# A change to a kernel

A Trainium2 kernel in raw Bass. Each change is traced through the code before it is run; then its result is given, and at the end why.

## The inputs

From the reference program:

~~~python
kernel_name = 'mk_conv_preact_d4_conv_nhwc96_e064d3'
~~~

The reference program's inputs, by name, type and shape:

~~~text
x: float32 [8, 64, 64, 96]
L0_conv_in_proj_w: float32 [384, 96]
L0_conv_conv_w: float32 [192, 1, 3, 3]
L0_conv_conv_b: float32 [192]
L0_conv_x_proj_w: float32 [4, 48, 192]
L0_conv_dt_proj_w: float32 [4, 192, 16]
L0_conv_dt_proj_b: float32 [4, 192]
L0_conv_A_logs: float32 [768, 16]
L0_conv_Ds: float32 [768]
L0_conv_ln_gamma: float32 [192]
L0_conv_ln_beta: float32 [192]
L0_conv_out_proj_w: float32 [96, 192]
L1_conv_in_proj_w: float32 [384, 96]
L1_conv_conv_w: float32 [192, 1, 3, 3]
L1_conv_conv_b: float32 [192]
L1_conv_x_proj_weight: float32 [4, 38, 192]
L1_conv_dt_projs_weight: float32 [4, 192, 6]
L1_conv_dt_projs_bias: float32 [4, 192]
L1_conv_A_logs: float32 [768, 16]
L1_conv_Ds: float32 [768]
L1_conv_out_norm_w: float32 [192]
L1_conv_out_norm_b: float32 [192]
L1_conv_out_proj_w: float32 [96, 192]
L2_conv_in_proj_w: float32 [384, 96]
L2_conv_conv_w: float32 [192, 1, 3, 3]
L2_conv_conv_b: float32 [192]
L2_conv_x_proj_w: float32 [4, 38, 192]
L2_conv_dt_projs_w: float32 [4, 192, 6]
L2_conv_dt_projs_b: float32 [4, 192]
L2_conv_A_logs: float32 [4, 192, 16]
L2_conv_Ds: float32 [4, 192]
L2_conv_ln_g: float32 [192]
L2_conv_ln_b: float32 [192]
L2_conv_out_proj_w: float32 [96, 192]
L3_conv_W_in: float32 [384, 96]
L3_conv_conv_w: float32 [192, 3]
L3_conv_conv_b: float32 [192]
L3_conv_W_x: float32 [38, 192]
L3_conv_W_dt: float32 [192, 6]
L3_conv_b_dt: float32 [192]
L3_conv_A_log: float32 [192, 16]
L3_conv_D: float32 [192]
L3_conv_W_out: float32 [96, 192]
~~~

## The kernel

This version passes the check below. Parts that the changes do not touch are left out, as marked.

~~~python
from contextlib import ExitStack
import numpy as np
import concourse.bass as bass
from concourse import mybir
F32 = mybir.dt.float32
BF16 = mybir.dt.bfloat16
ALU = mybir.AluOpType
ACT = mybir.ActivationFunctionType
P = 128
NBATCH, SIDE, DM = 8, 64, 96
L = SIDE * SIDE
DI = 2 * DM
NS = 16
RMAX = 16
PAIRS = NBATCH // 2
TILES = 3
BANK = 512
BANKS_L = L // BANK
ROWS_PER_BANK = BANK // SIDE
CH = 1024
HALVES = CH // BANK
NCH = L // CH
PAD = SIDE + 2
GN_EPS = LN_EPS = 1e-5
KINDS = ["cross", "snake", "cross", "causal"]
# ... lines 26 to 33 stand in the diff
    if kind != "snake":
        return [(slice(0, SIDE), natural[:, a:b, :])]
    lo, hi = SIDE - 1 - a, SIDE - 1 - b
    flipped = natural[:, lo:(hi if hi >= 0 else None):-1, 1::2]
    return [(slice(0, None, 2), natural[:, a:b, 0::2]), (slice(1, None, 2), flipped)]
def column_order(kind, image):
    if kind != "snake":
        return [(slice(0, SIDE), image.rearrange("p h w -> p w h"))]
    return [(slice(0, None, 2), image[:, 0::2, :].rearrange("p h w -> p w h")),
            (slice(1, None, 2), image[:, 1::2, ::-1].rearrange("p h w -> p w h"))]
def stage_semaphores(nc, ctx, names):
    return {n: ctx.enter_context(nc.semaphore(n)) for n in names.split()}
def clear(nc, sem):
    for s in sem.values():
        nc.sync.sem_clear(s)
    nc.all_engine_barrier()
def to_channels_stage(nc, T, x_in, x_t):
    names = ("tokens_in transposed copied tokens_used stored")
    blocks = L // P
    with ExitStack() as ctx:
        sem = stage_semaphores(nc, ctx, names)
        tokens = ctx.enter_context(nc.sbuf_tensor("tokens", [P, blocks, DM], F32))
        chan = ctx.enter_context(nc.sbuf_tensor("chan", [DM, L], F32))
        ps = ctx.enter_context(nc.psum_tensor("ps_t", [P, 2, BANK], F32))
        with nc.Block() as block:
            @block.sync
            def _(sp):
                with sp.Fori(0, NBATCH) as b:
# ... lines 62 to 67 left out
            def _(pe):
                pe.sem_inc(sem["tokens_used"], 1)
                with pe.Fori(0, NBATCH) as b:
                    pe.wait_ge(sem["tokens_in"], b * 16 + 16)
                    for c in range(BANKS_L):
                        pe.wait_ge(sem["copied"], b * BANKS_L + (c + 1))
                        for j in range(4):
                            mm = pe.transpose(ps[0:DM, c % 2, j * P:(j + 1) * P], tokens[:, 4 * c + j, :],
                                              T["ident"][:, :])
                            if j == 3:
                                mm.then_inc(sem["transposed"], 1)
                    pe.wait_ge(sem["transposed"], b * BANKS_L + BANKS_L)
                    pe.sem_inc(sem["tokens_used"], 1)
            @block.scalar
            def _(act):
                act.sem_inc(sem["copied"], 2)
                act.sem_inc(sem["stored"], 16)
# ... lines 85 to 91 left out
def setup_stage(nc, T, W, layers, neg_a):
    names = ("logs_in exp_done neg_done stored")
    with ExitStack() as ctx:
        sem = stage_semaphores(nc, ctx, names)
        cols = [DIRS[KINDS[n]] * TILES * NS for n in layers]
        logs = [ctx.enter_context(nc.sbuf_tensor(f"logs{n}", [P, c], F32)) for n, c in zip(layers, cols)]
        with nc.Block() as block:
            @block.sync
            def _(sp):
# ... lines 101 to 108 left out
            def _(act):
# ... lines 110 to 113 left out
            def _(dve):
# ... lines 115 to 118 left out
def expand_stage(nc, kind, T, W, x_t, useq, zgate):
    K = DIRS[kind]
# ... lines 121 to 127 left out
    with ExitStack() as ctx:
        sem = stage_semaphores(nc, ctx, names)
        def sb(name, shape, dt=F32):
            return ctx.enter_context(nc.sbuf_tensor(name + W["tag"], shape, dt))
# ... lines 132 to 142 left out
        ps = ctx.enter_context(nc.psum_tensor("ps_e" + W["tag"], [P, 4, BANK], F32))
# ... lines 144 to 151 left out
        with nc.Block() as block:
            @block.sync
            def _(sp):
# ... lines 155 to 178 left out
            def _(pe):
                pe.wait_ge(sem["w_in"], 48)
                with pe.Fori(0, PAIRS) as p:
# ... lines 182 to 189 left out
                    for t in range(TILES):
                        for which in range(2):
                            for c in range(BANKS_L):
                                cols = slice(c * BANK, (c + 1) * BANK)
                                pe.wait_ge(sem["ps_free"], p * PER + (m + 1))
                                o = which * DI
                                if t != 1:
                                    mm = pe.matmul(ps[:, m % 4, :], win[:, o:o + P], xn[:, t // 2, cols],
                                                   start=True, stop=True)
                                else:
                                    for b in range(2):
                                        mm = pe.matmul(ps[64 * b:64 * b + 64, m % 4, :], win[:, o + P:o + DI],
# ... lines 202 to 207 left out
            def _(act):
# ... lines 209 to 214 left out
                with act.Fori(0, PAIRS) as p:
# ... lines 216 to 222 left out
                    def take(t, which):
                        nonlocal m
                        for c in range(BANKS_L):
# ... lines 226 to 234 left out
                            else:
# ... lines 236 to 238 left out
                                dst = zb[:].rearrange("p (h w) -> p h w", w=SIDE)
# ... lines 240 to 242 left out
                                else:
                                    lo = SIDE - 1 - a
                                    hi = lo - ROWS_PER_BANK
# ... lines 246 to 253 left out
                    def first_sequence(t):
# ... lines 255 to 257 left out
                        dst = us[0][:].rearrange("p (h w) -> p h w", w=SIDE)
# ... lines 259 to 272 left out
            def _(dve):
# ... lines 274 to 278 left out
                with dve.Fori(0, PAIRS) as p:
# ... lines 280 to 290 left out
                    dve.tensor_tensor(dev[:], mv[:, :, 0], gmean[:], ALU.subtract).then_inc(sem["small"], 1)
                    dve.wait_ge(sem["small"], p * 5 + 2)
                    dve.tensor_tensor(dev[:], dev[:], dev[:], ALU.mult).then_inc(sem["small"], 1)
                    dve.wait_ge(sem["small"], p * 5 + 3)
                    dve.tensor_tensor(var[:], dev[:], mv[:, :, 1], ALU.add).then_inc(sem["centred"], 1)
                    dve.wait_ge(sem["group_ps"], p * 2 + 2)
                    dve.tensor_scalar(rstd[:], psg[0:DM, 2:4], GN_EPS, None, ALU.add).then_inc(sem["small"], 1)
# ... lines 298 to 300 left out
                    dve.scalar_tensor_tensor(out=nbias[:], in0=gmean[:], scalar=-1.0, in1=rstd[:], op0=ALU.mult,
                                             op1=ALU.mult).then_inc(sem["scale_ready"], 1)
                    for t in range(TILES):
# ... lines 304 to 306 left out
                        for tap in range(TAPS):
# ... lines 308 to 313 left out
                            if tap == 0:
                                dve.tensor_scalar(a, src, w, None, ALU.mult).then_inc(sem["conv_step"], 1)
                            else:
                                dve.wait_ge(sem["conv_step"], p * CONVS + (t * TAPS + tap))
                                dve.scalar_tensor_tensor(out=a, in0=src, scalar=w, in1=a, op0=ALU.mult,
                                                         op1=ALU.add).then_inc(sem["conv_step"], 1)
                        dve.wait_ge(sem["conv_step"], p * CONVS + (t + 1) * TAPS)
                        dve.sem_inc(sem["conv_free"], 1)
            @block.gpsimd
            def _(pool):
                if K == 1:
                    return
                with pool.Fori(0, PAIRS) as p:
                    for t in range(TILES):
                        pool.wait_ge(sem["silu_done"], p * TILES + (t + 3))
                        r = p * (TILES * (K - 1)) + t * (K - 1)
                        pool.wait_ge(sem["seq_out"], p * (16 * K * TILES) + 16 * K * (t + 1))
                        pool.sem_inc(sem["free_seen"], 1)
                        img = us[0][:].rearrange("p (h w) -> p h w", w=SIDE)
                        col = us[1][:].rearrange("p (w h) -> p w h", h=SIDE)
                        for rows, view in column_order(kind, img):
                            ins = pool.tensor_copy(col[:, :, rows], view)
                        ins.then_inc(sem["rotated"], 1)
                        pool.tensor_copy(us[2][:], us[0][:, ::-1]).then_inc(sem["rotated"], 1)
                        pool.wait_ge(sem["rotated"], r + 1)
                        pool.sem_inc(sem["free_seen"], 1)
                        pool.tensor_copy(us[3][:], us[1][:, ::-1]).then_inc(sem["rotated"], 1)
        clear(nc, sem)
def scan_stage(nc, kind, T, W, useq, neg_a, yseq):
    K = DIRS[kind]
# ... lines 344 to 397 stand in the diff
                def load(C, j):
                    sp.dma_start(u[j][:], useq[C].rearrange("t q l -> q t l")).then_inc(sem["x_full"], 16)
                    k = C // (PAIRS * NCH)
                    sp.dma_start(wx[j][:], W["wx"][k]).then_inc(sem["x_full"], 16)
                    sp.dma_start(wdt[j][:], W["wdt"][k]).then_inc(sem["x_full"], 16)
                    sp.dma_start(bdt[j][:], W["bdt"][k]).then_inc(sem["x_full"], 16)
# ... lines 404 to 410 stand in the diff
                load(0, 0)
                sp.dma_start(pick[:], W["pick"].bitcast(BF16)).then_inc(sem["pick_in"], 16)
                stack(0, 0)
# ... lines 414 to 420 stand in the diff
                                stack(C + 1, (q + 1) % 2)
                            sp.wait_ge(sem["y_copied"], C * TILES + (t + 2))
                            j = (q * TILES + t) % 2
                            sp.dma_start(yseq[C, t], ybuf[j][:]).then_inc(sem["y_even"] if j == 0 else sem["y_odd"], 16)
                sp.wait_ge(sem["y_even"], 8 * NC * TILES + 16)
                sp.wait_ge(sem["y_odd"], 8 * NC * TILES + 32)
                sp.wait_ge(sem["x_full"], 80 * (NC + 1))
# ... lines 428 to 699 stand in the diff
                    for e in events:
# ... lines 701 to 707 stand in the diff
    K = DIRS[kind]
    norm = kind != "causal"
    assert not (last and kind == "snake")
    names = ("w_in y_in y_used first_sum paired summed dsum x_in x_free gate_in0 gate_in1 centred_full "
             "squared var_full rooted inverted normed affine gated out_full out_free out_stored x_done "
             "x_stored")
    with ExitStack() as ctx:
        sem = stage_semaphores(nc, ctx, names)
        def sb(name, shape, dt=F32):
            return ctx.enter_context(nc.sbuf_tensor(name + W["tag"], shape, dt))
        yb = [sb(f"yb{k}", [P, L]) for k in range(K)]
        ub = sb("ub", [P, L])
        total = sb("total", [P, TILES, L])
        xr = sb("xr", [DM, 2, L])
# ... lines 722 to 726 left out
        zc = [sb(f"zc{j}", [P, TILES, BANK]) for j in range(2)]
        sq = sb("sq", [P, TILES, BANK])
        root = sb("root", [P, TILES, BANK])
        tn = sb("tn", [P, TILES, BANK])
        ob = sb("ob", [P, 2, 4, DM])
        cent = ctx.enter_context(nc.psum_tensor("cent" + W["tag"], [P, TILES, BANK], F32))
        varp = ctx.enter_context(nc.psum_tensor("varp" + W["tag"], [P, TILES, BANK], F32))
        outp = ctx.enter_context(nc.psum_tensor("outp" + W["tag"], [P, 2, BANK], F32))
        y_v = yseq.rearrange("(k p c) t q l -> k p c t q l", p=PAIRS, c=NCH)
        u_v = useq.rearrange("(k p c) t q l -> k p c t q l", p=PAIRS, c=NCH)
# ... lines 737 to 739 left out
        def store_tokens(sp, p, c):
            sp.wait_ge(sem["x_done"], p * NB + (c + 1))
            for b in range(2):
                sp.dma_start(out[p * 2 + b, c * BANK:(c + 1) * BANK, :].rearrange("(j q) d -> q j d", q=P),
                             ob[:, b]).then_inc(sem["out_stored"], 16)
        def residual(dve, p, c):
# ... lines 746 to 750 left out
            for b in range(2):
# ... lines 752 to 754 left out
                for cols, view in first_order(kind, img, (a, a + ROWS_PER_BANK)):
                    ins = dve.tensor_tensor(view, view, src[:, :, cols], ALU.add)
            ins.then_inc(sem["x_done"], 1)
        with nc.Block() as block:
            @block.sync
            def _(sp):
                for dst, name in ((wo, "wo"), (ds, "ds"), (lng, "lng"), (lnb, "lnb"), (centre_by, "centre"),
                                  (average_by, "average")):
                    sp.dma_start(dst[:], W[name]).then_inc(sem["w_in"], 16)
# ... lines 764 to 774 left out
                        sp.wait_ge(sem["gated"], p * NB + (c + 1))
# ... lines 776 to 791 left out
            def _(pe):
                def mix(dst, src_of, mats, ready_inc):
                    for d in range(TILES):
                        for n, s in enumerate(MATES[d]):
                            mm = pe.matmul(dst[:, d, :], mats[:, s, d, :], src_of(s), start=(n == 0),
# ... lines 797 to 801 left out
                def project(p, c):
                    pe.wait_ge(sem["gated"], p * NB + (c + 3))
# ... lines 804 to 807 left out
                    for b in range(2):
                        half = slice(64 * b, 64 * b + 64)
                        if not last:
                            pe.matmul(outp[0:DM, b, :], wo[:, 2 * b * DM:(2 * b + 1) * DM], tn[:, 2 * b, :],
                                      start=True, stop=False)
                            mm = pe.matmul(outp[0:DM, b, :], wo[half, DM:2 * DM], tn[half, 1, :],
                                           start=False, stop=True)
                        else:
                            for j in range(4):
# ... lines 817 to 821 left out
                                mm = pe.matmul(o, xr[:, b, c * BANK + j * P:c * BANK + (j + 1) * P],
# ... lines 823 to 841 left out
            def _(act):
# ... lines 843 to 850 left out
                            act.activation(root[:], varp[:], ACT.Sqrt, bias=T["eps"][:, 0:1]).then_inc(sem["rooted"], 1)
# ... lines 852 to 863 left out
            def _(dve):
# ... lines 865 to 874 left out
                with dve.Fori(0, PAIRS) as p:
                    dve.wait_ge(sem["gated"], p * NB + 2)
                    for t in range(TILES):
# ... lines 878 to 880 left out
                        def add(view, acc_view, i, done=False):
# ... lines 882 to 911 left out
            def _(pool):
                pool.sem_inc(sem["gated"], 2)
# ... lines 914 to 932 left out
                        pool.tensor_tensor(tn[:], src, zc[c % 2][:], ALU.mult).then_inc(sem["gated"], 1)
        clear(nc, sem)
def build(nc, args, out, layers=(0, 1, 2, 3)):
# ... lines 936 to 945 left out
    with ExitStack() as ctx:
        T = {}
        for name, shape, dt in (("ident", [P, P], F32), ("group", [DM, DM], F32),
                                ("eps", [P, 1], F32), ("zeros", [P, TILES * NS], F32)):
            T[name] = ctx.enter_context(nc.sbuf_tensor(f"t_{name}", shape, dt))
        loaded = ctx.enter_context(nc.semaphore("tables_in"))
        filled = ctx.enter_context(nc.semaphore("tables_filled"))
        with nc.Block() as block:
            @block.sync
            def _(sp):
# ... lines 956 to 959 left out
            def _(dve):
# ... lines 961 to 973 left out
def constants():
# ... lines 975 to 979 left out
    one = 0x3F80
    pick = np.zeros((3, 2, NS, TILES, NS, P), np.uint16)
# ... lines 982 to 992 left out
def layer_arrays(n, w):
    K = DIRS[KINDS[n]]
    xp, dt, db, al, dsk = w["xp"], w["dt"], w["db"], w["al"], w["ds"]
    R = dt.shape[2]
    wx = np.zeros((K, P, TILES, 96), np.float32)
    wdt = np.zeros((K, 32, TILES, P), np.float32)
# ... lines 999 to 1050 left out
~~~

## The check

Each version is built for the chip and then run in the instruction-level simulator with its race detector on. The run must end, and the outputs must be finite and agree with the reference within bounds. A version can fail by a data race, a semaphore race, a deadlock, NaN or inf, wrong values, a read of memory that it has not written, or a refusal by the build. The simulator fills memory that was never written with NaN and refuses most reads of bytes that still belong to an earlier tile.

## Change 1, to the kernel above

~~~diff
--- before.py
+++ after.py
@@ -26,8 +26,11 @@
 DIRS = {"cross": 4, "snake": 4, "causal": 1}
 STEPS = TILES * NS
 LAST_USE = (2, 1, 3)
-LAG, C_LAG = 4, 3
-XDBL_AFTER, DELTA_AFTER = 2, 6
+LAG, C_LAG, AHEAD, RING = 6, 4, 2, 3
+XDBL_AFTER = [(0, 11), (1, 1)]
+DELTA_AFTER = [(1, 7), (1, 12), (2, 3)]
+LOGS_AT = (2, 8)
+FINISH_AT = 10
 STORE_AT = 1
 def first_order(kind, natural, rows=(0, SIDE)):
     a, b = rows
@@ -344,54 +347,53 @@
     G = K * PAIRS
     NC = G * NCH
     BODY_CHUNKS = 2
-    BS = BODY_CHUNKS * STEPS
-    BT = BODY_CHUNKS * TILES
     events = []
     for q in range(BODY_CHUNKS):
         for t in range(TILES):
             for n in range(NS):
                 events.append(("step", q, t, n))
-                if t == TILES - 1 and n == XDBL_AFTER:
-                    events.append(("xdbl", q + 1, 0, 0))
-                if n == DELTA_AFTER:
-                    events.append(("delta", q + (t + 1) // TILES, (t + 1) % TILES, 0))
+                if (t, n) in XDBL_AFTER:
+                    events.append(("xdbl", q + 1, XDBL_AFTER.index((t, n)), 0))
+                if (t, n) in DELTA_AFTER:
+                    events.append(("delta", q + 1, DELTA_AFTER.index((t, n)), 0))
     NE = len(events)
+    EC = NE // BODY_CHUNKS
+    PRE = HALVES + TILES
+    step_at = [v for v, e in enumerate(events) if e[0] == "step"]
+    BS = len(step_at)
     def step_of(e):
         return e[1] * STEPS + e[2] * NS + e[3]
-    names = ("pick_in x_full b_full c_full b_multiplied c_copied decay_ready h_ready state_saved "
-             "state_zeroed gated reduced delta_full raw_ready clamped exp_ready log_ready softplus_step "
+    def projections_after(s):
+        return range(step_at[s] + 1, step_at[s + 1]) if s + 1 < len(step_at) else ()
+    def ahead(s, k, C0):
+        v = step_at[(s + k) % BS]
+        return events[v], C0 + BODY_CHUNKS * ((s + k) // BS), v
+    names = ("pick_in x_full slot_full c_full b_multiplied c_copied decay_ready h_ready state_saved "
+             "state_zeroed gated reduced raw_ready clamped exp_ready log_ready excess_step final_step "
              "delta_ready du_ready split_hi dts_ready rest_ready split_mid split_lo stacked y_copied "
              "y_even y_odd zeroed")
     with ExitStack() as ctx:
         sem = stage_semaphores(nc, ctx, names)
         def sb(name, shape, dt=F32):
             return ctx.enter_context(nc.sbuf_tensor(name + W["tag"], shape, dt))
+        def ring(name, n, shape=(P, CH), dt=F32):
+            return [sb(f"{name}{j}", list(shape), dt) for j in range(n)]
         pick = sb("pick", [96, TILES, NS, P], BF16)
-        u = [sb(f"u{j}", [P, TILES, CH]) for j in range(2)]
-        wx = [sb(f"wx{j}", [P, TILES, 96]) for j in range(2)]
-        wdt = [sb(f"wdt{j}", [32, TILES, P]) for j in range(2)]
-        bdt = [sb(f"bdt{j}", [P, TILES]) for j in range(2)]
-        na = [sb(f"na{j}", [P, TILES * NS]) for j in range(2)]
-        bc = [sb(f"bc{j}", [96, 2, CH], BF16) for j in range(2)]
+        u, wx, wdt = ring("u", 2, (P, TILES, CH)), ring("wx", 2, (P, TILES, 96)), ring("wdt", 2, (32, TILES, P))
+        bdt, na, bc = ring("bdt", 2, (P, TILES)), ring("na", 2, (P, TILES * NS)), ring("bc", 2, (96, 2, CH), BF16)
         hi, mid, lo = (sb(n, [64, CH], BF16) for n in ("hi", "mid", "lo"))
         rest = sb("rest", [64, CH])
-        dts = [sb(f"dts{j}", [32, CH]) for j in range(2)]
-        raw, clamp, ex, ln, one = (sb(n, [P, CH]) for n in ("raw", "clamp", "ex", "ln", "one"))
-        delta = [sb(f"delta{j}", [P, CH]) for j in range(2)]
-        du = [sb(f"du{j}", [P, CH]) for j in range(2)]
-        decay = [sb(f"decay{j}", [P, CH]) for j in range(2)]
-        dbu = [sb(f"dbu{j}", [P, CH]) for j in range(2)]
-        h = [sb(f"h{j}", [P, CH]) for j in range(3)]
-        csb = [sb(f"csb{j}", [P, CH]) for j in range(2)]
-        gh = [sb(f"gh{j}", [P, CH]) for j in range(2)]
+        dts = ring("dts", 2, (32, CH))
+        raw, ex, one = ring("raw", TILES), ring("ex", TILES), ring("one", TILES)
+        delta, du, ybuf = ring("delta", 2), ring("du", 2), ring("ybuf", 2)
+        decay, dbu, h, csb, gh = (ring(n, RING) for n in ("decay", "dbu", "h", "csb", "gh"))
         state = sb("state", [P, TILES * NS])
-        nothing = sb("nothing", [P, 1])
-        ybuf = [sb(f"ybuf{j}", [P, CH]) for j in range(2)]
         slot = [ctx.enter_context(nc.psum_tensor(f"slot{j}" + W["tag"], [P, CH], F32)) for j in range(2)]
         psc = ctx.enter_context(nc.psum_tensor("psc" + W["tag"], [P, CH], F32))
         psy = ctx.enter_context(nc.psum_tensor("psy" + W["tag"], [P, CH], F32))
-        def halves():
-            return [slice(a * BANK, (a + 1) * BANK) for a in range(HALVES)]
+        HALF = [slice(a * BANK, (a + 1) * BANK) for a in range(HALVES)]
+        def slot_of(v):
+            return slot[(v + PRE) % 2]
         with nc.Block() as block:
             @block.sync
             def _(sp):
@@ -404,7 +406,7 @@
                     sp.dma_start(na[j][:], neg_a[k]).then_inc(sem["x_full"], 16)
                 def stack(C, j):
                     for n, (part, ready) in enumerate([(hi, sem["split_hi"]), (mid, sem["split_mid"]), (lo, sem["split_lo"])]):
-                        sp.wait_ge(ready, C + 1)
+                        sp.wait_ge(ready, C * HALVES + HALVES)
                         for s in range(2):
                             sp.dma_start(bc[j][32 * n:32 * n + 32, s, :], part[32 * s:32 * s + 32, :])\
                                 .then_inc(sem["stacked"], 16)
@@ -414,7 +416,7 @@
                 with sp.Fori(0, NC // BODY_CHUNKS) as i:
                     for q in range(BODY_CHUNKS):
                         C = i * BODY_CHUNKS + q
-                        sp.wait_ge(sem["h_ready"], C * STEPS + 2)
+                        sp.wait_ge(sem["h_ready"], C * STEPS + RING)
                         load((C + 1) % NC, (q + 1) % 2)
                         for t in range(TILES):
                             if t == TILES - 1:
@@ -428,272 +430,280 @@
                 sp.wait_ge(sem["stacked"], 96 * (NC + 1))
             @block.tensor
             def _(pe):
-                def x_dbl(C, j, slot_j):
-                    pe.wait_ge(sem["x_full"], C * 80 + 80)
-                    for cols in halves():
-                        for t in range(TILES):
-                            mm = pe.matmul(slot[slot_j][0:96, cols], wx[j][:, t, :], u[j][:, t, cols],
-                                           start=(t == 0), stop=(t == TILES - 1))
-                    mm.then_inc(sem["b_full"], 1)
                 def wait_released(e, C0):
-                    kind_, q, t, n = e
-                    if kind_ == "step":
+                    what, q, t, n = e
+                    if what == "step":
                         pe.wait_ge(sem["b_multiplied"], C0 * STEPS + (step_of(e) + 1))
-                    elif kind_ == "delta":
+                    elif what == "delta":
                         pe.wait_ge(sem["raw_ready"], C0 * TILES + (q * TILES + t + 1))
                     else:
-                        pe.wait_ge(sem["dts_ready"], C0 + (q + 1))
-                        pe.wait_ge(sem["rest_ready"], C0 + (q + 1))
-                def issue(e, C0, v):
-                    kind_, q, t, n = e
-                    if kind_ == "xdbl":
-                        x_dbl(C0 + q, q % 2, v % 2)
-                    elif kind_ == "delta":
-                        pe.wait_ge(sem["dts_ready"], C0 + (q + 1))
-                        for cols in halves():
-                            mm = pe.matmul(slot[v % 2][:, cols], wdt[q % 2][:, t, :], dts[q % 2][:, cols],
+                        pe.wait_ge(sem["dts_ready"], C0 * HALVES + (q * HALVES + t + 1))
+                        pe.wait_ge(sem["rest_ready"], C0 * HALVES + (q * HALVES + t + 1))
+                def fill(e, C0, v):
+                    what, q, t, n = e
+                    dst = slot_of(v)
+                    if what == "xdbl":
+                        pe.wait_ge(sem["x_full"], C0 * 80 + 80 * (q + 1))
+                        for s in range(TILES):
+                            mm = pe.matmul(dst[0:96, HALF[t]], wx[q % 2][:, s, :], u[q % 2][:, s, HALF[t]],
+                                           start=(s == 0), stop=(s == TILES - 1))
+                    elif what == "delta":
+                        pe.wait_ge(sem["dts_ready"], C0 * HALVES + HALVES * (q + 1))
+                        for cols in HALF:
+                            mm = pe.matmul(dst[:, cols], wdt[q % 2][:, t, :], dts[q % 2][:, cols],
                                            start=True, stop=True)
-                        mm.then_inc(sem["b_full"], 1)
                     else:
                         if t == 0 and n == 0:
                             pe.wait_ge(sem["stacked"], C0 * 96 + 96 * (q + 1))
-                        for cols in halves():
-                            mm = pe.matmul(slot[v % 2][:, cols], pick[:, t, n, :], bc[q % 2][:, 0, cols],
+                        for cols in HALF:
+                            mm = pe.matmul(dst[:, cols], pick[:, t, n, :], bc[q % 2][:, 0, cols],
                                            start=True, stop=True)
-                        mm.then_inc(sem["b_full"], 1)
+                    mm.then_inc(sem["slot_full"], 1)
                 def broadcast_c(e, C0):
-                    kind_, q, t, n = e
-                    if kind_ != "step":
-                        return
+                    what, q, t, n = e
                     pe.wait_ge(sem["c_copied"], C0 * STEPS + (step_of(e) + 1))
-                    for cols in halves():
+                    for cols in HALF:
                         mm = pe.matmul(psc[:, cols], pick[:, t, n, :], bc[q % 2][:, 1, cols],
                                        start=True, stop=True)
                     mm.then_inc(sem["c_full"], 1)
                 def reduce(e, C0):
-                    kind_, q, t, n = e
-                    if kind_ != "step":
-                        return
-                    S = C0 * STEPS + step_of(e)
-                    pe.wait_ge(sem["gated"], S + 4)
+                    what, q, t, n = e
+                    s = step_of(e)
+                    pe.wait_ge(sem["gated"], C0 * STEPS + (s + 1 + RING))
                     if n == 0:
                         pe.wait_ge(sem["y_copied"], C0 * TILES + (q * TILES + t + 1))
-                    for cols in halves():
-                        mm = pe.matmul(psy[:, cols], T["ident"][:, :], gh[step_of(e) % 2][:, cols],
+                    for cols in HALF:
+                        mm = pe.matmul(psy[:, cols], T["ident"][:, :], gh[s % RING][:, cols],
                                        start=(n == 0), stop=(n == NS - 1), skip_group_check=True)
                     mm.then_inc(sem["reduced"], 1)
                 pe.wait_ge(sem["zeroed"], 1)
-                for cols in halves():
+                for cols in HALF:
                     mm = pe.matmul(psy[:, cols], T["ident"][:, :], gh[0][:, cols], start=True, stop=True)
-                mm.then_inc(sem["reduced"], 2)
-                issue(("xdbl", 0, 0, 0), 0, 0)
-                issue(("delta", 0, 0, 0), 0, 1)
+                mm.then_inc(sem["reduced"], RING)
+                pre = [("xdbl", 0, a, 0) for a in range(HALVES)] + [("delta", 0, t, 0) for t in range(TILES)]
+                first = pre + events[:LAG]
                 pe.wait_ge(sem["pick_in"], 16)
-                for v in range(LAG):
-                    if v < 2:
-                        wait_released([("xdbl", 0, 0, 0), ("delta", 0, 0, 0)][v], 0)
-                    else:
-                        wait_released(events[v - 2], 0)
-                    issue(events[v], 0, v)
-                    if v < C_LAG:
-                        broadcast_c(events[v], 0)
-                with pe.Fori(0, G * NCH // BODY_CHUNKS) as i:
+                for j, e in enumerate(first):
+                    if j >= 2:
+                        wait_released(first[j - 2], 0)
+                    fill(e, 0, j - PRE)
+                    if PRE <= j < PRE + C_LAG:
+                        broadcast_c(e, 0)
+                with pe.Fori(0, NC // BODY_CHUNKS) as i:
                     C0 = i * BODY_CHUNKS
-                    for v in range(NE):
-                        reduce(events[v], C0)
-                        w = v + C_LAG
-                        broadcast_c(events[w % NE], C0 + BODY_CHUNKS * (w // NE))
+                    for v, e in enumerate(events):
+                        if e[0] == "step":
+                            reduce(e, C0)
+                            c, Cc, _ = ahead(step_of(e), C_LAG, C0)
+                            broadcast_c(c, Cc)
                         w = v + LAG
-                        prev = events[(w - 2) % NE]
-                        wait_released(prev, C0 + BODY_CHUNKS * ((w - 2) // NE))
-                        issue(events[w % NE], C0 + BODY_CHUNKS * (w // NE), w)
+                        wait_released(events[(w - 2) % NE], C0 + BODY_CHUNKS * ((w - 2) // NE))
+                        fill(events[w % NE], C0 + BODY_CHUNKS * (w // NE), w)
             @block.vector
             def _(dve):
                 def multiply(e, C0, v):
-                    _, q, t, n = e
+                    what, q, t, n = e
                     s = step_of(e)
-                    S = C0 * STEPS + s
                     T_ = q * TILES + t
-                    dve.wait_ge(sem["b_full"], C0 * (NE // BODY_CHUNKS) + (v + 3))
+                    dve.wait_ge(sem["slot_full"], C0 * EC + (v + 1 + PRE))
                     if n == 0:
                         dve.wait_ge(sem["du_ready"], C0 * TILES + (T_ + 1))
-                    dve.wait_ge(sem["h_ready"], S + 1)
-                    dve.tensor_tensor(dbu[s % 2][:], du[T_ % 2][:], slot[v % 2][:], ALU.mult)\
+                    dve.wait_ge(sem["h_ready"], C0 * STEPS + (s + 1))
+                    dve.tensor_tensor(dbu[s % RING][:], du[T_ % 2][:], slot_of(v)[:], ALU.mult)\
                         .then_inc(sem["b_multiplied"], 1)
                 def scan(e, C0, g):
-                    _, q, t, n = e
+                    what, q, t, n = e
                     s = step_of(e)
-                    S = C0 * STEPS + s
-                    dve.wait_ge(sem["decay_ready"], S + 1)
-                    dve.wait_ge(sem["b_multiplied"], S + 1)
-                    dve.wait_ge(sem["gated"], S + 1)
-                    dve.wait_ge(sem["state_saved"], S + 1)
+                    S = C0 * STEPS
+                    dve.wait_ge(sem["decay_ready"], S + (s + 1))
+                    dve.wait_ge(sem["b_multiplied"], S + (s + 1))
+                    dve.wait_ge(sem["gated"], S + (s + 1))
+                    dve.wait_ge(sem["state_saved"], S + (s + 1))
                     if q == 0 and t == 0 and n == 0:
                         dve.wait_ge(sem["state_zeroed"], g + 1)
                     k = t * NS + n
-                    dve.tensor_tensor_scan(h[s % 3][:], decay[s % 2][:], dbu[s % 2][:], state[:, k:k + 1],
+                    dve.tensor_tensor_scan(h[s % RING][:], decay[s % RING][:], dbu[s % RING][:], state[:, k:k + 1],
                                            ALU.mult, ALU.add).then_inc(sem["h_ready"], 1)
-                def remainder(C, v):
-                    dve.wait_ge(sem["split_hi"], C + 1)
-                    dve.tensor_tensor(rest[:], slot[v % 2][0:64, :], hi[:], ALU.subtract).then_inc(sem["rest_ready"], 1)
-                def last_part(C):
-                    dve.wait_ge(sem["split_mid"], C + 1)
-                    dve.tensor_tensor(lo[:], rest[:], mid[:], ALU.subtract).then_inc(sem["split_lo"], 1)
-                def clamp_raw(TT):
+                def remainder(H0, a, v):
+                    dve.wait_ge(sem["split_hi"], H0 + 1)
+                    dve.tensor_tensor(rest[:, HALF[a]], slot_of(v)[0:64, HALF[a]], hi[:, HALF[a]], ALU.subtract)\
+                        .then_inc(sem["rest_ready"], 1)
+                def last_part(H0, a):
+                    dve.wait_ge(sem["split_mid"], H0 + 1)
+                    dve.tensor_tensor(lo[:, HALF[a]], rest[:, HALF[a]], mid[:, HALF[a]], ALU.subtract)\
+                        .then_inc(sem["split_lo"], 1)
+                def clamp(TT, t):
                     dve.wait_ge(sem["raw_ready"], TT + 1)
-                    dve.tensor_scalar(clamp[:], raw[:], 30.0, None, ALU.min).then_inc(sem["clamped"], 1)
+                    dve.tensor_scalar(ex[t][:], raw[t][:], 30.0, None, ALU.min).then_inc(sem["clamped"], 1)
+                def one_plus(TT, t):
+                    dve.wait_ge(sem["exp_ready"], TT + 1)
+                    dve.tensor_scalar(one[t][:], ex[t][:], 1.0, 1.0, ALU.min, ALU.add).then_inc(sem["excess_step"], 1)
+                def rounded(TT, t):
+                    dve.wait_ge(sem["excess_step"], TT * 2 + 1)
+                    dve.scalar_tensor_tensor(out=one[t][:], in0=one[t][:], scalar=1.0, in1=ex[t][:],
+                                             op0=ALU.subtract, op1=ALU.subtract).then_inc(sem["excess_step"], 1)
+                def log_corrected(TT, t):
+                    dve.wait_ge(sem["log_ready"], TT + 1)
+                    dve.wait_ge(sem["excess_step"], TT * 2 + 2)
+                    dve.scalar_tensor_tensor(out=one[t][:], in0=one[t][:], scalar=-1.2e-7, in1=ex[t][:],
+                                             op0=ALU.max, op1=ALU.subtract).then_inc(sem["final_step"], 1)
                 def softplus(TT, T_):
-                    dve.wait_ge(sem["exp_ready"], TT + 1)
-                    dve.tensor_scalar(one[:], ex[:], 1.0, 1.0, ALU.min, ALU.add).then_inc(sem["softplus_step"], 1)
-                    dve.wait_ge(sem["softplus_step"], TT * 3 + 1)
-                    dve.scalar_tensor_tensor(out=one[:], in0=one[:], scalar=1.0, in1=ex[:], op0=ALU.subtract,
-                                             op1=ALU.subtract).then_inc(sem["softplus_step"], 1)
-                    dve.wait_ge(sem["softplus_step"], TT * 3 + 2)
-                    dve.wait_ge(sem["log_ready"], TT + 1)
-                    dve.scalar_tensor_tensor(out=one[:], in0=one[:], scalar=-1.2e-7, in1=ln[:], op0=ALU.max,
-                                             op1=ALU.subtract).then_inc(sem["softplus_step"], 1)
-                    dve.wait_ge(sem["softplus_step"], TT * 3 + 3)
-                    dve.scalar_tensor_tensor(out=delta[T_ % 2][:], in0=one[:], scalar=-1.0, in1=raw[:],
+                    t = T_ % TILES
+                    dve.wait_ge(sem["final_step"], TT + 1)
+                    dve.scalar_tensor_tensor(out=delta[T_ % 2][:], in0=one[t][:], scalar=-1.0, in1=raw[t][:],
                                              op0=ALU.mult, op1=ALU.max).then_inc(sem["delta_ready"], 1)
-                dve.sem_inc(sem["h_ready"], 2)
+                dve.sem_inc(sem["h_ready"], RING)
                 dve.memset(gh[0][:], 0.0).then_inc(sem["zeroed"], 1)
-                remainder(0, 0)
-                last_part(0)
-                clamp_raw(0)
+                for a in range(HALVES):
+                    remainder(a, a, a - PRE)
+                    last_part(a, a)
+                for t in range(TILES):
+                    clamp(t, t)
+                    one_plus(t, t)
+                    rounded(t, t)
+                log_corrected(0, 0)
                 softplus(0, 0)
-                multiply(events[0], 0, 0)
+                for k in range(AHEAD):
+                    multiply(events[step_at[k]], 0, step_at[k])
                 per_g = NCH // BODY_CHUNKS
                 with dve.Fori(0, G) as g:
                     with dve.Fori(0, per_g) as half:
                         C0 = (g * per_g + half) * BODY_CHUNKS
-                        for v, e in enumerate(events):
-                            if e[0] == "xdbl":
-                                remainder(C0 + e[1], v)
-                                continue
-                            if e[0] == "delta":
-                                clamp_raw(C0 * TILES + (e[1] * TILES + e[2]))
-                                continue
-                            _, q, t, n = e
-                            w = v + 1
-                            while events[w % NE][0] != "step":
-                                w += 1
-                            multiply(events[w % NE], C0 + BODY_CHUNKS * (w // NE), w % NE)
+                        for s, v in enumerate(step_at):
+                            e = events[v]
+                            what, q, t, n = e
+                            multiply(*ahead(s, AHEAD, C0))
+                            for w in projections_after(s + AHEAD - 1):
+                                if events[w][0] == "xdbl":
+                                    remainder(C0 * HALVES + (events[w][1] * HALVES + events[w][2]), events[w][2], w)
                             scan(e, C0, g)
-                            if t == TILES - 1 and n == XDBL_AFTER + 2:
-                                last_part(C0 + (q + 1))
-                            if n == DELTA_AFTER + 3:
-                                T_ = q * TILES + t + 1
+                            for w in projections_after(s):
+                                if events[w][0] == "delta":
+                                    clamp(C0 * TILES + (events[w][1] * TILES + events[w][2]), events[w][2])
+                            for a in range(HALVES):
+                                if (t, n - 2) == XDBL_AFTER[a]:
+                                    last_part(C0 * HALVES + ((q + 1) * HALVES + a), a)
+                            for d in range(TILES):
+                                if (t, n - 2) == DELTA_AFTER[d]:
+                                    one_plus(C0 * TILES + ((q + 1) * TILES + d), d)
+                                if (t, n - 3) == DELTA_AFTER[d]:
+                                    rounded(C0 * TILES + ((q + 1) * TILES + d), d)
+                            T_ = q * TILES + t + 1
+                            if n == FINISH_AT:
+                                log_corrected(C0 * TILES + T_, T_ % TILES)
+                            if n == FINISH_AT + 1:
                                 softplus(C0 * TILES + T_, T_)
-                dve.wait_ge(sem["b_full"], NC // BODY_CHUNKS * NE + 2 + LAG - 1)
+                dve.wait_ge(sem["slot_full"], NC * EC + PRE + LAG - 1)
                 dve.sem_inc(sem["b_multiplied"], 1)
             @block.scalar
             def _(act):
-                def decay_of(e, C0):
-                    _, q, t, n = e
+                def decay_of(e, C0, v):
+                    what, q, t, n = e
                     s = step_of(e)
                     if n == 0:
                         act.wait_ge(sem["delta_ready"], C0 * TILES + (q * TILES + t + 1))
                     act.wait_ge(sem["h_ready"], C0 * STEPS + (s + 1))
                     k = t * NS + n
-                    act.activation(decay[s % 2][:], delta[(q * TILES + t) % 2][:], ACT.Exp,
+                    act.activation(decay[s % RING][:], delta[(q * TILES + t) % 2][:], ACT.Exp,
                                    scale=na[q % 2][:, k:k + 1]).then_inc(sem["decay_ready"], 1)
-                def copy_c(e, C0):
+                def copy_c(e, C0, v):
                     s = step_of(e)
-                    S = C0 * STEPS + s
-                    act.wait_ge(sem["c_full"], S + 1)
-                    act.wait_ge(sem["gated"], S + 2)
-                    act.copy(csb[s % 2][:], psc[:]).then_inc(sem["c_copied"], 1)
-                def save(e, C0):
-                    s = step_of(e)
-                    k = e[2] * NS + e[3]
-                    act.wait_ge(sem["h_ready"], C0 * STEPS + (s + 3))
-                    act.copy(state[:, k:k + 1], h[s % 3][:, CH - 1:CH]).then_inc(sem["state_saved"], 1)
-                def copy_projected(C, v, j):
-                    act.wait_ge(sem["b_full"], v)
-                    act.copy(hi[:], slot[j][0:64, :]).then_inc(sem["split_hi"], 1)
-                    act.copy(dts[C[1] % 2][:], slot[j][64:96, :]).then_inc(sem["dts_ready"], 1)
-                def second_part(C):
-                    act.wait_ge(sem["rest_ready"], C + 1)
-                    act.copy(mid[:], rest[:]).then_inc(sem["split_mid"], 1)
-                def add_bias(v, j, t, par):
-                    act.wait_ge(sem["b_full"], v)
-                    act.activation(raw[:], slot[j][:], ACT.Identity, bias=bdt[par][:, t:t + 1])\
+                    act.wait_ge(sem["c_full"], C0 * STEPS + (s + 1))
+                    act.wait_ge(sem["gated"], C0 * STEPS + (s + 1))
+                    act.copy(csb[s % RING][:], psc[:]).then_inc(sem["c_copied"], 1)
+                def save(s, C0):
+                    k = s % STEPS
+                    act.wait_ge(sem["h_ready"], C0 * STEPS + (s + 1 + RING))
+                    act.copy(state[:, k:k + 1], h[s % RING][:, CH - 1:CH]).then_inc(sem["state_saved"], 1)
+                def copy_projected(C0, q, a, v):
+                    act.wait_ge(sem["slot_full"], C0 * EC + (v + 1 + PRE))
+                    act.copy(hi[:, HALF[a]], slot_of(v)[0:64, HALF[a]]).then_inc(sem["split_hi"], 1)
+                    act.copy(dts[q % 2][:, HALF[a]], slot_of(v)[64:96, HALF[a]]).then_inc(sem["dts_ready"], 1)
+                def second_part(H0, a):
+                    act.wait_ge(sem["rest_ready"], H0 + 1)
+                    act.copy(mid[:, HALF[a]], rest[:, HALF[a]]).then_inc(sem["split_mid"], 1)
+                def add_bias(C0, q, t, v):
+                    act.wait_ge(sem["slot_full"], C0 * EC + (v + 1 + PRE))
+                    act.activation(raw[t][:], slot_of(v)[:], ACT.Identity, bias=bdt[q % 2][:, t:t + 1])\
                         .then_inc(sem["raw_ready"], 1)
-                def exp_log(TT):
+                def exponential(TT, t):
                     act.wait_ge(sem["clamped"], TT + 1)
-                    act.activation(ex[:], clamp[:], ACT.Exp).then_inc(sem["exp_ready"], 1)
-                    act.wait_ge(sem["exp_ready"], TT + 1)
-                    act.activation(ln[:], ex[:], ACT.Ln, bias=1.0).then_inc(sem["log_ready"], 1)
+                    act.activation(ex[t][:], ex[t][:], ACT.Exp).then_inc(sem["exp_ready"], 1)
+                def logarithm(TT, t):
+                    act.wait_ge(sem["excess_step"], TT * 2 + 2)
+                    act.activation(ex[t][:], ex[t][:], ACT.Ln, bias=1.0).then_inc(sem["log_ready"], 1)
                 def copy_y(C0, T_):
                     j = (T_ + 1) % 2
-                    act.wait_ge(sem["reduced"], C0 * STEPS + (T_ * NS + 2))
+                    act.wait_ge(sem["reduced"], C0 * STEPS + (T_ * NS + RING))
                     stores = sem["y_even"] if j == 0 else sem["y_odd"]
                     act.wait_ge(stores, C0 * (8 * TILES) + (8 * T_ + (8 if j == 0 else 16)))
                     act.copy(ybuf[j][:], psy[:]).then_inc(sem["y_copied"], 1)
                 act.sem_inc(sem["c_copied"], 1)
-                act.sem_inc(sem["state_saved"], 3)
+                act.sem_inc(sem["state_saved"], RING)
                 act.sem_inc(sem["y_even"], 16)
                 act.sem_inc(sem["y_odd"], 32)
-                copy_projected((0, 0), 1, 0)
-                second_part(0)
-                add_bias(2, 1, 0, 0)
-                exp_log(0)
-                decay_of(events[0], 0)
+                for a in range(HALVES):
+                    copy_projected(0, 0, a, a - PRE)
+                    second_part(a, a)
+                for t in range(TILES):
+                    add_bias(0, 0, t, HALVES + t - PRE)
+                    exponential(t, t)
+                for t in range(TILES):
+                    logarithm(t, t)
+                for k in range(AHEAD):
+                    decay_of(events[step_at[k]], 0, 0)
+                copy_c(events[0], 0, 0)
                 per_g = NCH // BODY_CHUNKS
                 with act.Fori(0, G) as g:
-                    act.wait_ge(sem["h_ready"], g * (NCH * STEPS) + 2)
-                    act.wait_ge(sem["state_saved"], g * (NCH * STEPS) + 3)
+                    act.wait_ge(sem["h_ready"], g * (NCH * STEPS) + RING)
+                    act.wait_ge(sem["state_saved"], g * (NCH * STEPS) + RING)
                     act.copy(state[:], T["zeros"][:, 0:TILES * NS]).then_inc(sem["state_zeroed"], 1)
                     with act.Fori(0, per_g) as half:
                         C0 = (g * per_g + half) * BODY_CHUNKS
-                        act.activation(nothing[:], T["eps"][:], ACT.Ln)
-                        for v, e in enumerate(events):
-                            full = C0 * (NE // BODY_CHUNKS) + (v + 3)
-                            if e[0] == "xdbl":
-                                copy_projected((C0 + e[1], e[1]), full, v % 2)
-                                continue
-                            if e[0] == "delta":
-                                add_bias(full, v % 2, e[2], e[1] % 2)
-                                continue
-                            _, q, t, n = e
-                            w = v + 1
-                            while events[w % NE][0] != "step":
-                                w += 1
-                            decay_of(events[w % NE], C0 + BODY_CHUNKS * (w // NE))
-                            copy_c(e, C0)
-                            if step_of(e) > 0:
-                                u_ = v - 1
-                                while events[u_][0] != "step":
-                                    u_ -= 1
-                                save(events[u_], C0)
+                        for s, v in enumerate(step_at):
+                            what, q, t, n = events[v]
+                            for w in projections_after(s + AHEAD - 1):
+                                if events[w][0] == "xdbl":
+                                    copy_projected(C0, events[w][1], events[w][2], w)
+                                else:
+                                    add_bias(C0, events[w][1], events[w][2], w)
+                            copy_c(*ahead(s, 1, C0))
+                            decay_of(*ahead(s, AHEAD, C0))
+                            if s > 0:
+                                save(s - 1, C0)
                             if n == STORE_AT:
-                                T_ = q * TILES + t
-                                copy_y(C0, T_)
-                            if t == TILES - 1 and n == XDBL_AFTER + 1:
-                                second_part(C0 + (q + 1))
-                            if n == DELTA_AFTER + 1:
-                                exp_log(C0 * TILES + (q * TILES + t + 1))
-                        save(events[NE - 1], C0)
-                act.wait_ge(sem["c_full"], NC * STEPS + 1)
-                act.wait_ge(sem["gated"], NC * STEPS + 3)
-                act.sem_inc(sem["c_copied"], C_LAG - 1)
+                                copy_y(C0, q * TILES + t)
+                            for a in range(HALVES):
+                                if (t, n - 1) == XDBL_AFTER[a]:
+                                    second_part(C0 * HALVES + ((q + 1) * HALVES + a), a)
+                            for d in range(TILES):
+                                if (t, n - 1) == DELTA_AFTER[d]:
+                                    exponential(C0 * TILES + ((q + 1) * TILES + d), d)
+                            if (t, n) == LOGS_AT:
+                                for d in range(TILES):
+                                    logarithm(C0 * TILES + ((q + 1) * TILES + d), d)
+                        save(BS - 1, C0)
+                act.wait_ge(sem["c_full"], NC * STEPS + 2)
+                act.wait_ge(sem["gated"], NC * STEPS + RING)
+                act.sem_inc(sem["c_copied"], C_LAG - 2)
                 copy_y(NC, 0)
             @block.gpsimd
             def _(pool):
                 def gate(e, C0):
                     s = step_of(e)
-                    S = C0 * STEPS + s
-                    pool.wait_ge(sem["h_ready"], S + 3)
-                    pool.wait_ge(sem["c_copied"], S + 2)
-                    pool.wait_ge(sem["reduced"], S + 1)
-                    pool.tensor_tensor(gh[s % 2][:], h[s % 3][:], csb[s % 2][:], ALU.mult).then_inc(sem["gated"], 1)
+                    S = C0 * STEPS
+                    pool.wait_ge(sem["h_ready"], S + (s + 1 + RING))
+                    pool.wait_ge(sem["c_copied"], S + (s + 2))
+                    pool.wait_ge(sem["reduced"], S + (s + 1))
+                    pool.tensor_tensor(gh[s % RING][:], h[s % RING][:], csb[s % RING][:], ALU.mult)\
+                        .then_inc(sem["gated"], 1)
                 def delta_u(C0, T_):
                     q, t = T_ // TILES, T_ % TILES
                     pool.wait_ge(sem["delta_ready"], C0 * TILES + (T_ + 1))
-                    pool.wait_ge(sem["x_full"], (C0 + q) * 80 + 80)
+                    pool.wait_ge(sem["x_full"], C0 * 80 + 80 * (q + 1))
                     pool.tensor_tensor(du[T_ % 2][:], delta[T_ % 2][:], u[q % 2][:, t, :], ALU.mult)\
                         .then_inc(sem["du_ready"], 1)
-                pool.sem_inc(sem["gated"], 3)
+                pool.sem_inc(sem["gated"], RING)
                 delta_u(0, 0)
                 with pool.Fori(0, NC // BODY_CHUNKS) as i:
                     C0 = i * BODY_CHUNKS
@@ -701,7 +711,7 @@
                         if e[0] != "step":
                             continue
                         gate(e, C0)
-                        if e[3] == DELTA_AFTER + 4:
+                        if e[3] == FINISH_AT + 2:
                             delta_u(C0, e[1] * TILES + e[2] + 1)
         clear(nc, sem)
 def merge_stage(nc, kind, T, W, useq, yseq, zgate, x_t, out, last):
~~~

### Trace

1. The hunks, in order.
 - Constants: `LAG` 4→6, `C_LAG` 3→4, new `AHEAD=2`, `RING=3`; projection positions become lists.
 - Stage head: event list, `EC`, `PRE`, `step_at`, `ahead`, semaphore names (`slot_full`, `excess_step`, `final_step`).
 - Buffers: rings of three for `decay dbu h csb gh`; three each of `raw ex one`; `clamp`, `ln`, `nothing` go.
 - SP: `split_*` counted by halves, `h_ready` offset becomes `RING`.
 - PE: `fill`, `broadcast_c`, `reduce`, a longer prologue.
 - DVE: multiply two ahead, softplus spread out, a new tail.
 - ACT: copies and decays ahead, logs grouped, a new tail.
 - Pool: offsets of three, `delta_u` at n=12.

2. Event indices. Per chunk there are 48 steps + 2 xdbl + 3 delta, so `EC`=53 and `NE`=106. In chunk 0: steps 0..11 are v0..11, xdbl0 v12, steps 12..17 v13..18, xdbl1 v19, steps 18..23 v20..25, delta0 v26, steps 24..28 v27..31, delta1 v32, steps 29..35 v33..39, delta2 v40, steps 36..47 v41..52. `NE` is even, so `slot[(v + PRE) % 2]` agrees across bodies.

3. Does SBUF fit? Bytes per partition: pick 12288, u 24576, wx 2304, wdt 3072, bdt 24, na 384, bc 8192, hi/mid/lo 6144, rest 4096, dts 8192, raw/ex/one 36864, delta/du/ybuf 24576, five rings of three 61440, state 192, tables about 1092. The total is about 193.4 KB; the Trainium skill's SBUF page gives about 208 KiB usable. It fits. PSUM stays at 4+4+4+4 KiB = 16 KiB, all eight banks.

4. Rings. `h_ready` starts at 3, so decay and multiply of step s, waiting for s+1, follow scan s-3. Scan s waits `gated` s+1 (gate s-3) and `state_saved` s+1 (save s-3), which frees `h[s%3]`. `copy_c` waits `gated` s+1, which frees `csb`. Gate waits `reduced` s+1, i.e. reduce s-3, which frees `gh`. All agree with a ring of three.

5. Softplus buffers. ACT rewrites `raw[1]` at iteration 27; the old value was read by softplus at s=11, and ACT waited for that `delta_ready` before decaying step 16 at iteration 14. `raw[2]`: written at iteration 34, old read at s=27, waited before step 32's decay at iteration 30. `ex[2]` is clamped at s=35 after its old `log_corrected` at s=26. The in-place Ln waits `excess_step` TT*2+2, so both DVE reads of the exponential are complete. The increments go one_plus 25, rounded 26, then 30, 31, then 37, 38, in tile order; logs at s=40 and `log_corrected` of the next chunk's tile 0 at s=42 match.

6. xdbl halves. ACT copies `hi` then `dts`; DVE `remainder` waits `split_hi`, so it can read partitions 0-63 of a bank while ACT reads 64-95. The skill's PSUM page says different quadrants of one bank may be accessed together, which closes that. PE refills only after both `dts_ready` and `rest_ready`. Overwriting `hi` for the next chunk waits for the fill of v12, and PE queued that after its own `stacked` wait at v0; SP waits for both halves with `C * HALVES + HALVES`.

7. Prologue. `first` has 5+6=11 fills. The last, v5, waits for v3: `b_multiplied` ≥ 4. DVE multiplies 0 and 1 before its loop, 2 in iteration 0, and 3 in iteration 1 after scan 0 brings `h_ready` to 4. `broadcast_c` of step 3 waits `c_copied` ≥ 4, which is 1 plus copies 0, 1, 2; copy 2 is the first item of ACT iteration 1 and needs only `gated` 3. The start runs through.

8. Middle trip. At v=8 PE fills v14 and needs xdbl0 released. ACT iteration 10 waits for `slot_full` 18, supplied at PE v=6; DVE iteration 10 multiplies step 12 (v13, filled at PE v=7) and then runs `remainder`. No cycle. At a tile boundary, PE at step 16T-1 needs multiply 16T+3, which needs scan 16T, and this does not need the pending reduce. No cycle.

9. C tail. Broadcasts reach step NC*48+3, needing `c_copied` ≥ NC*48+4. Supply is 1 initial + 1 prologue copy + NC*48 loop copies = NC*48+2, and `act.sem_inc(sem["c_copied"], C_LAG - 2)` adds 2. It matches; its waits, `c_full` NC*48+2 and `gated` NC*48+3, are reachable from PE broadcasts and earlier gates alone.

10. B tail: is the matching supply also right? In the last body C0+2=NC. At v=103, w=109 and the release is `events[107 % 106]` = step 1: `b_multiplied` ≥ NC*48+2. At v=104, w=110 and the release is event 2, step 2: ≥ NC*48+3. At v=105, w=111, step 3: ≥ NC*48+4.
 The supply has no initial increment: two prologue multiplies (`for k in range(AHEAD)`) plus 96 per body give NC*48+2. So v=103 passes, and v=104 needs the DVE tail.

11. The tail is `dve.wait_ge(sem["slot_full"], NC * EC + PRE + LAG - 1)`, i.e. 53*NC+10, then `dve.sem_inc(sem["b_multiplied"], 1)`. Before v=104 does its fill, `slot_full` is 11 prologue fills plus 53*NC-2, which is 53*NC+9. The tenth is exactly the fill of w=110, which waits for `b_multiplied` NC*48+3. DVE waits for that fill before its increment. This is a cycle.
 Even without it, one increment gives NC*48+3, short of the NC*48+4 wanted at v=105.

12. Can anything else raise `b_multiplied`? Only `multiply` and this tail do; the scan stage is entirely printed. Against the old constants: `LAG` 4 needed NC*48+2, one ahead gave NC*48+1, and one increment closed it, after a wait for every fill but the last. The new lag needs two extra releases, and the first is needed before the penultimate fill. The disagreement is real.

13. Consequences: PE never reaches v=105, so the last `reduce` is missing. ACT's `copy_y(NC, 0)` waits `reduced` NC*48+3 for ever, and SP waits for its final `y_copied`. This happens at the end of the first scan stage on every schedule.

14. Weighing: buffer reuse, PSUM sharing, the prologue and the C tail all closed. The B tail is a certain circular wait between PE and DVE, with no data fault found before it. The forecast is a deadlock.

Verdict before the run: it deadlocks (chance of passing: 3 in 100).

### Result

The version deadlocked.

~~~text
DeadlockException: Deadlock detected!
simulate(): machine quiescent with 9 timeline(s) still parked — deadlock:
  Core 0: DVE waits for PE, PE waits for DVE.
  The program has branches, so an instruction said to be still to come may never run.
  Core 0: DVE is stuck at I-4077 (EventSemaphore): slot_full (Sem137) is 3401 and must be >= 3402. PE I-1530 (Matmult, kernel.py:459) adds 1 on each pass of its loop, and PE is stuck in that loop at I-2666; 105 more instructions would add to it.
  Core 0: PE is stuck at I-2666 (Matmult, kernel.py:459): b_multiplied (Sem139) is 3074 and must be >= 3075. DVE I-4077 (EventSemaphore) would add 1, but DVE is stuck at it.
  Core 0: PL is stuck at I-5850 (EventSemaphore): barrier_Pool_Activation_PE_DVE_SP_gather (Sem96) is 0 and must be >= 4. SP I-5847 (Drain, just before kernel.py:51) would add 1, but comes 7 instructions after I-25558, where SP is stuck; 87 more instructions would add to it.
  Core 0: SP is stuck at I-25558 (FusedRegOps, just before kernel.py:426): y_copied (Sem161) is 192 and must be >= 193. ACT I-5196 (TensorCopy, kernel.py:640) would add 1, but comes 1 instruction after I-5195, where ACT is stuck.
  Core 0: ACT is stuck at I-5195 (EventSemaphore, just before kernel.py:640): reduced (Sem146) is 3074 and must be >= 3075. PE I-1522 (Matmult, kernel.py:476) adds 1 on each pass of its loop, and PE is stuck in that loop at I-2666; 95 more instructions would add to it.
~~~

## Trying a fix

Step 11 found this fault. DVE holds at `slot_full` 3401 of 3402, that is 53*64+10. PE holds at `b_multiplied` 3074 of 3075, before that very fill. The repair must supply two increments, both unlocked by fill 3401, which itself waited for count 3074.

~~~diff
--- before.py
+++ after.py
@@ -594,6 +594,6 @@
                             if n == FINISH_AT + 1:
                                 softplus(C0 * TILES + T_, T_)
-                dve.wait_ge(sem["slot_full"], NC * EC + PRE + LAG - 1)
-                dve.sem_inc(sem["b_multiplied"], 1)
+                dve.wait_ge(sem["slot_full"], NC * EC + PRE + AHEAD + 2)
+                dve.sem_inc(sem["b_multiplied"], LAG - AHEAD - 2)
             @block.scalar
             def _(act):
~~~

The wait becomes NC * EC + 9, which PE reaches without help, and the increment of 2 brings `b_multiplied` to NC * STEPS + 4, the last count PE wants. Fill 3401 already waited for every multiply, so the increment is ordered after all of them. The last two fills are read by nobody, and the C tail uses the same form. No space changes. The remaining risk is a race or wrong value in later stages that the deadlock hid. Chance of passing: 88 in 100.

The patched version passed the check.

The passing run bears out the count and the circular wait, and shows no later race or wrong value in the simulator; the patched version was not run on a chip. The patch cures the fault. It adds no order beyond what the refills need and keeps every part of the change. The last two fills are not waited for by name, and nothing reads them; the tail before the patch already left out the last one. Only the first increment has to come before fill 3402: the second could also have waited for fill 3402, so "both unlocked by fill 3401" describes this patch and is not a need of every repair. No other printed tail needs mending.

## Why change 1 failed

A tail must supply every release that the last `LAG` refills want beyond what the consumer produced, and before each release it may wait only for a fill that needs neither that release nor a later one. The rule follows from this code's counts. The passing kernel, at `LAG` 4 with one multiply ahead, was one release short, and only before its last fill, so its wait for every fill but that one was sound. By the code's semaphore counts a chip would hang too (not run).

The trace in hindsight. The forecast of a deadlock was right, and by the right cause. Steps 10 and 11 decided it.

Two side claims are false. Step 7: copy 2 "needs only `gated` 3"; `copy_c` also waits for `c_full` 3, which PE's prologue broadcast of step 2 supplies. Step 8: "PE at step 16T-1 needs multiply 16T+3" fails at T=1. Step 15 is v16 and releases v20, which is step 18, so it needs scan 15. Neither changes the finding.

ACT parked at `reduced`, past its `c_copied` tail, supports step 9. The patched version's pass supports the conclusions of steps 3 to 8 in the simulator, not the two false claims.

To carry over. When a change alters how far a producer or consumer runs ahead in a software pipeline, recount the tail: every release the last trips wait for, the total supplied, and whether the tail's own wait asks for a fill that needs that release. The rule comes from this code's counts and the message.
